# A change to a kernel

A Trainium2 kernel in raw Bass. Each change is traced through the code before it is run; then its result is given, and at the end why.

## The inputs

From the reference program:

~~~python
kernel_name = 'mk_vit_tower_d4_tok_img1024_r4_341d21'
~~~

The reference program's inputs, by name, type and shape:

~~~text
x: float32 [16, 3, 96, 96]
L0_tok_ln1_w: float32 [768]
L0_tok_ln1_b: float32 [768]
L0_tok_lin_w: float32 [768, 256]
L0_tok_lin_b: float32 [256]
L0_tok_ln2_w: float32 [256]
L0_tok_ln2_b: float32 [256]
L0_tok_pos_embedding: float32 [1, 37, 256]
L0_tok_cls_token: float32 [1, 1, 256]
L0_attn_qkv_w: float32 [768, 256]
L0_attn_qkv_b: float32 [768]
L0_attn_proj_w: float32 [256, 256]
L0_attn_proj_b: float32 [256]
L0_attn_rel_pos_emb: float32 [511, 256]
L0_ffn_Ws: float32 [256, 8]
L0_ffn_bs: float32 [8]
L0_ffn_Wg: float32 [8, 256, 688]
L0_ffn_Wu: float32 [8, 256, 688]
L0_ffn_Wd: float32 [8, 688, 256]
L1_attn_Wq: float32 [256, 256]
L1_attn_Wk: float32 [256, 256]
L1_attn_Wv: float32 [256, 256]
L1_attn_Wo: float32 [256, 256]
L1_attn_lq1: float32 [8]
L1_attn_lk1: float32 [8]
L1_attn_lq2: float32 [8]
L1_attn_lk2: float32 [8]
L1_attn_rms_w: float32 [16]
L1_ffn_gate_w: float32 [16, 256]
L1_ffn_expert_bias: float32 [16]
L1_ffn_w1: float32 [16, 256, 256]
L1_ffn_w2: float32 [16, 256, 256]
L1_ffn_w3: float32 [16, 256, 256]
L1_ffn_sw1: float32 [256, 256]
L1_ffn_sw2: float32 [256, 256]
L1_ffn_sw3: float32 [256, 256]
L2_attn_Wq: float32 [256, 1024]
L2_attn_Wk: float32 [256, 1024]
L2_attn_Wv: float32 [256, 1024]
L2_attn_Wo: float32 [1024, 256]
L2_attn_null_k: float32 [1, 16, 1, 64]
L2_attn_null_v: float32 [1, 16, 1, 64]
L2_attn_logit_scale: float32 [16]
L2_ffn_router_weight: float32 [64, 256]
L2_ffn_expert_bias: float32 [64]
L2_ffn_w1: float32 [64, 256, 128]
L2_ffn_w2: float32 [64, 128, 256]
L2_ffn_sw1: float32 [512, 256]
L2_ffn_sw2: float32 [256, 512]
L3_attn_Wq: float32 [256, 256]
L3_attn_Wv: float32 [256, 256]
L3_attn_Wo: float32 [256, 256]
L3_attn_Wg: float32 [256, 256]
L3_attn_beta: float32 [16]
L3_attn_ln_gamma: float32 [256]
L3_attn_ln_beta: float32 [256]
L3_ffn_gate_w: float32 [256, 16]
L3_ffn_gate_b: float32 [16]
L3_ffn_w1: float32 [16, 256, 352]
L3_ffn_b1: float32 [16, 352]
L3_ffn_w3: float32 [16, 256, 352]
L3_ffn_b3: float32 [16, 352]
L3_ffn_w2: float32 [16, 352, 256]
L3_ffn_b2: float32 [16, 256]
L3_ffn_sw1: float32 [256, 704]
L3_ffn_sb1: float32 [704]
L3_ffn_sw3: float32 [256, 704]
L3_ffn_sb3: float32 [704]
L3_ffn_sw2: float32 [704, 256]
L3_ffn_sb2: float32 [256]
~~~

## The kernel

This version passes the check below. Parts that the changes do not touch are left out, as marked.

~~~python
from contextlib import ExitStack
import numpy as np
import concourse.bass as bass
from concourse import mybir
ALU = mybir.AluOpType
ACT = mybir.ActivationFunctionType
AX = mybir.AxisListType
F32 = mybir.dt.float32
F32R = mybir.dt.float32r
P = 128
B, T, D = 16, 37, 256
N = B * T
HN = N // 2
NPAD = 640
TT = NPAD // P
PB = B * (T - 1)
HP = PB // 2
PD = 768
# ... lines 19 to 24 stand in the diff
SENTINEL = -3.0e38
TAKEN = -2.0e38
LAMBDA_INIT = 0.8 - 0.6 * float(np.exp(-0.3 * 12))
RING = 4
CAPACITY = 2 * ((512 * 6 + 63) // 64)
class AttentionPlan:
# ... lines 31 to 40 left out
        self.at = sum(len(a.steps) for a in before)
# ... lines 42 to 47 left out
        self.e, self.k, self.f, self.shared, self.glu, self.bias = e, k, f, shared, glu, bias
# ... lines 49 to 54 left out
        self.width = (6 if glu else 4) * P + (2 if bias else 0)
        self.col = sum(m.e for m in before)
# ... lines 57 to 67 left out
        self.at = sum(2 * m.chunks for m in before)
# ... lines 69 to 78 left out
class NormPlan:
    def __init__(self, n, src, out, after, cols=N, kc=KD, ones="mean_d", w=None, b=None):
        self.n, self.src, self.out, self.after, self.cols = n, src, out, after, cols
        self.kc, self.ones, self.w, self.b = kc, ones, w, b
        self.hc = cols // 2
        self.tiles = [(t, min(P, cols - t * P)) for t in range(TT)]
        self.pieces = [(0, 0, self.hc, 7, 0), (1, self.hc, 3 * P - self.hc, 7, self.hc),
                       (1, 3 * P, cols - 3 * P, 6, P)]
def packed(fields):
    at, out = 0, {}
    for name, width in fields:
        out[name] = (at, width)
# ... lines 91 to 97 stand in the diff
    ("q_b", 2), ("k_b", 2), ("v_b", 2), ("proj_b", 2), ("lambdas", 32), ("rms_w", 1),
    ("null_k", 8), ("null_v", 8), ("logit_scale", 8), ("beta", 2), ("gamma", 2), ("ln_beta", 2),
    ("sb2", 2), ("router_b", E_ALL)])
WEIGHTS_LO, WEIGHTS_LO_W = packed([("lin", PK * D), ("qkv0", KD * 3 * D), ("o0", KD * D),
                                   ("qkv1", KD * 3 * D), ("o1", KD * D)])
WEIGHTS_2, WEIGHTS_2_W = packed([("qkv2", KD * 3 * 1024), ("o2", 8 * D)])
WEIGHTS_3, WEIGHTS_3_W = packed([("qkv3", KD * 3 * D), ("o3", KD * D)])
def vit_tower(nc, ins, out, last_stage=99):
    ctx = ExitStack()
    with ctx:
        sems = {}
        def sem(name):
            if name not in sems:
                sems[name] = ctx.enter_context(nc.semaphore(name))
            return sems[name]
# ... lines 113 to 116 left out
        def spread(ap, axis, n):
            ap = ap.unsqueeze(axis)
            shape = list(ap.shape)
            shape[axis] = n
            return ap.broadcast_to(shape)
        ps = ctx.enter_context(nc.psum_tensor("ps", [P, 8, BANK], F32))
        consts = sb("consts", [P, CONSTS_W])
        vecs = sb("vecs", [P, VECS_W])
        weights = sb("weights", [P, max(WEIGHTS_LO_W, WEIGHTS_2_W, WEIGHTS_3_W)])
# ... lines 126 to 130 left out
        arena = sb("arena", [P, 8 * 2 * B * (T + 1)])
        x_hi, x_lo = (over(n, [P, KD, N], 4 * KD * N * i) for i, n in enumerate(("x_hi", "x_lo")))
        split = {}
        for glu, slots, cols in ((True, 2, 6 * P), (False, 4, 4 * P)):
# ... lines 135 to 142 left out
        scores = sb("scores", [P, 2, H * (T + 1)])
# ... lines 144 to 149 left out
        bias0 = sb("bias0", [P, H, T])
        small = sb("small", [P, 96])
# ... lines 152 to 164 left out
        def const(name):
            at, w = CONSTS[name]
            return consts[:, at:at + w]
        def vec(name, i=0, n=1):
            at = VECS[name][0] + i
            return vecs[:, at:at + n]
        def region(fields, name, k):
            at, w = fields[name]
            return weights[:, at:at + w].rearrange("p (k n) -> p k n", k=k)
        att_w = {0: (region(WEIGHTS_LO, "qkv0", KD), region(WEIGHTS_LO, "o0", KD)),
                 1: (region(WEIGHTS_LO, "qkv1", KD), region(WEIGHTS_LO, "o1", KD)),
                 2: (region(WEIGHTS_2, "qkv2", KD), region(WEIGHTS_2, "o2", 8)),
                 3: (region(WEIGHTS_3, "qkv3", KD), region(WEIGHTS_3, "o3", KD))}
        lin_w = region(WEIGHTS_LO, "lin", PK)
        ident = const("ident")
# ... lines 180 to 186 stand in the diff
        state = arena[:, 3 * KD * N:4 * KD * N].rearrange("p (k n) -> p k n", k=KD)
        gate3 = arena[:, 4 * KD * N:5 * KD * N].rearrange("p (k n) -> p k n", k=KD)
        normed3 = arena[:, 5 * KD * N:6 * KD * N].rearrange("p (k n) -> p k n", k=KD)
        q_all = q_raw[:, :].rearrange("p (m n) -> p m n", m=8)
        act_g = scores[:, 0:2, 0:HN]
        gated_u = scores[:, 0:2, HN:2 * HN]
# ... lines 193 to 202 left out
        def stack_parts(a, p, r, odd):
            S, slot = a.keys, 2 * (p % 2)
            rows = slice(64 * odd, 64 * odd + S)
# ... lines 206 to 209 left out
            img, half = divmod(r, 2)
# ... lines 211 to 222 left out
        gate_rows = {l: nc.dram_tensor(f"gate_rows{l}", [m.whole + H, N], F32, kind="Internal").ap()
                     for l, m in enumerate(MOE)}
        def chunk_walk(eng, m, body):
            for first, count, looped in m.segments:
                if looped:
                    with eng.Fori(0, count // RING) as i:
                        for j in range(RING):
                            body(i * RING + (first + j), first + j, i)
# ... lines 231 to 238 stand in the diff
                norms.append(NormPlan("ema", mixed, normed3, ("mixed", 1), w="gamma", b="ln_beta"))
            norms.append(NormPlan(f"moe{l}", h, xn, (f"h_att{l}", 4)))
        for at, s in enumerate(norms):
            s.index = at
            s.at = 2 * at
            s.cen = q_raw[:, 0:s.kc * s.cols].rearrange("p (k n) -> p k n", k=s.kc)
            s.sq = v_raw[:, 0:s.kc * s.cols].rearrange("p (k n) -> p k n", k=s.kc)
        norm_of = {s.n: s for s in norms}
# ... lines 247 to 261 stand in the diff
                w_in = ins[f"experts{l}"]
                def load_weights(c, place, i):
                    slot = place % RING
                    sp.dma_start(w_ring[:, slot, 0:m.width], w_in[c]).then_inc(sem(f"w_in{slot}"), 16)
                def load_gate(c, place, i):
                    if place < m.whole:
                        slot = place % RING
                        row = gate_rows[l][bass.ds(c, 1), :].broadcast_to([P, N])
                        sp.dma_start(g_ring[:, slot, :], row).then_inc(sem(f"gate_in{slot}"), 16)
                if l >= 1:
                    sp.wait_ge(sem("down_done"), m.at)
# ... lines 273 to 275 left out
                if l == 1:
                    sp.wait_ge(sem("ones_ready"), 1)
                if m.shared_chunks:
                    for s in range(m.shared_chunks):
                        sp.dma_start(gate_rows[l][s:s + 1, :], ones_row[:, :]).then_inc(sem(f"rows_out{l}"), 16)
                        n_rows += 1
                sp.wait_ge(sem("gates_ready"), l + 1)
                for f in range(m.per_expert):
                    at = m.shared_chunks + f * m.e
                    sp.dma_start(gate_rows[l][at:at + m.e, :], gates_t[0:m.e, 0:N]).then_inc(sem(f"rows_out{l}"), 16)
                    n_rows += 1
                sp.wait_ge(sem(f"rows_out{l}"), 16 * n_rows)
                for c in range(RING):
                    load_gate(c, c, 0)
                if m.tails:
                    for e in range(m.e):
                        r = m.tail_rows
                        row = gate_rows[l][m.shared_chunks + e:m.shared_chunks + e + 1, :].broadcast_to([r, N])
                        sp.dma_start(g_tail[e * r:(e + 1) * r, :], row).then_inc(sem(f"tail_in{l}"), 16)
                def stream(c, place, i):
                    if place < RING:
                        return
                    sp.wait_ge(sem("down_done"), m.at + i * (2 * RING) + 2 * (place - RING) + 2)
# ... lines 299 to 301 left out
                if l == 1:
                    sp.dma_start(weights[:, 0:WEIGHTS_2_W], ins["weights_2"]).then_inc(sem("att_w2"), 16)
                if l == 2:
                    sp.dma_start(weights[:, 0:WEIGHTS_3_W], ins["weights_3"]).then_inc(sem("att_w3"), 16)
            final = min(last_stage, 8)
            done = "h_embed" if final == 0 else f"h_{'moe' if final % 2 == 0 else 'att'}{(final - 1) // 2}"
            sp.wait_ge(sem(done), 1 if final == 0 else 4)
            sp.dma_start(out, h[:, :, :]).then_inc(sem("out_stored"), 16)
            sp.wait_ge(sem("out_stored"), 16)
# ... lines 311 to 322 stand in the diff
                    for k in range(s.kc):
                        mm = pe.matmul(ps[0:rows, 6, t:t + 1], s.sq[:, k, t * P:t * P + rows], const(s.ones)[:, 0:1],
                                       start=(k == 0), stop=(k == s.kc - 1))
                mm.then_inc(sem("var"), 1)
                pe.wait_ge(sem("rstd_ready"), s.index + 1)
                for t, rows in s.tiles:
                    bank, col = (7, t * P) if t < 3 else (6, (t - 2) * P)
                    mm = pe.matmul(ps[:, bank, col:col + rows], rstd[0:rows, t:t + 1].broadcast_to([rows, P]),
                                   ident[0:rows, 0:rows], start=True, stop=True)
                    if t in (2, TT - 1):
                        mm.then_inc(sem("rstd_spread"), 1)
            def project(l, w, chunks):
# ... lines 335 to 337 left out
                for m in range(3 * chunks):
                    for t in range(2):
                        if j >= 8:
                            pe.wait_ge(sem(f"proj_out{l}_{j % 2}"), (j - 8) // 2 + 1)
                        for k in range(KD):
                            mm = pe.matmul(ps[:, j % 8, 0:HN], w[:, k, m * P:(m + 1) * P],
                                           xn[:, k, t * HN:(t + 1) * HN], start=(k == 0), stop=(k == KD - 1))
                        mm.then_inc(sem(f"proj{l}"), 1)
                        j += 1
            def attention(l):
# ... lines 348 to 356 left out
                def score(s):
# ... lines 358 to 360 left out
                    for img in range(2):
                        tok = (2 * p + img) * T
                        for m in range(a.chunks):
# ... lines 364 to 366 left out
                            mm = pe.matmul(dst, q_all[:, i * a.chunks + m, tok:tok + 64],
                                           kb[:, m, :, 2 * p + img, :], start=(head % 8 == 0),
                                           stop=(head % 8 + a.hpc == 8), skip_group_check=True)
                    mm.then_inc(sem("score"), 1)
                def stack(p, r):
# ... lines 372 to 374 left out
                    for n in range(4):
                        img, m = divmod(4 * r + n, a.chunks)
                        mm = pe.transpose(ps[0:S, 4, n * P:(n + 1) * P], vv[:, m, 2 * p + img, :], ident)
                    mm.then_inc(sem(f"stack{l}"), 1)
                def turn_out(g):
# ... lines 380 to 385 left out
                    for n in range(a.group):
                        for m in range(a.chunks):
                            dst = ps[:, out_bank[l] + n // 2 + m // 4, (2 * n % 4 + m % 4) * P:(2 * n % 4 + m % 4 + 1) * P]
                            mm = pe.transpose(dst, out_view(l, g * a.group + n)[:, m * P:(m + 1) * P], ident)
                    mm.then_inc(sem("turned"), 1)
                def turn_probs(s):
# ... lines 392 to 397 left out
                    for g in range(8):
                        mm = pe.transpose(ps[:, 2 + g // 4, (g % 4) * P:(g % 4 + 1) * P],
                                          probs[:, s % 2, g * P:(g + 1) * P], ident)
                    mm.then_inc(sem("probs_turned"), 1)
                def values(s, part):
# ... lines 403 to 423 left out
                    if part == a.rounds - 1:
                        mm.then_inc(sem("valued"), 1)
# ... lines 426 to 442 left out
            def output(l, w_o, chunks, src, after):
                pe.wait_ge(sem(after[0]), after[1])
                for t in range(2):
                    for m in range(KD):
                        for k in range(chunks):
                            mm = pe.matmul(ps[:, 4 + 2 * m + t, 0:HN], w_o[:, k, m * P:(m + 1) * P],
                                           src[:, k, t * HN:(t + 1) * HN], start=(k == 0), stop=(k == chunks - 1))
                        mm.then_inc(sem("out_proj"), 1)
            def route(l):
# ... lines 452 to 455 left out
                for t in range(TT):
                    for k in range(KD):
                        mm = pe.matmul(ps[:, 0, t * m.e:(t + 1) * m.e], xn[:, k, t * P:(t + 1) * P],
                                       router_w[:, k, m.col:m.col + m.e], start=(k == 0), stop=(k == KD - 1))
                mm.then_inc(sem("logits"), 1)
                pe.wait_ge(sem("gated"), l + 1)
                for n, src in enumerate([router["gate"], router["hit"]][:2 if l == 2 else 1]):
                    for t in range(TT):
                        mm = pe.transpose(ps[0:m.e, 2 * n + t // 4, (t % 4) * P:(t % 4 + 1) * P],
                                          src[:, t, 0:m.e], ident)
                mm.then_inc(sem("gates_turned"), 1)
            def experts(l):
# ... lines 468 to 477 left out
                def up(place, i, t):
# ... lines 479 to 487 left out
                    for n in range(2 if m.glu else 1):
                        for k in range(KD):
                            cols = slice(t * HN, (t + 1) * HN)
                            mm = split_product(ps[:, bank_of(place, t) + n, 0:HN], (n * KD + k) * P, slot,
                                               x_hi[:, k, cols], x_lo[:, k, cols], k == 0, k == KD - 1)
                    mm.then_inc(sem("up_done"), 1)
                def down(place, i, t):
# ... lines 495 to 497 left out
                    for d in range(KD):
                        mm = split_product(ps[:, 2 * d + t, 0:HN], m.up_cols + d * P, slot, hid_hi[:, hid, :],
                                           hid_lo[:, hid, :], place == 0,
                                           2 * place + t >= total - 2 and not m.bias, skip_group_check=True)
                    mm.then_inc(sem("down_done"), 1)
# ... lines 503 to 513 left out
                    down(u // 2, 0, u % 2)
                if m.bias:
                    for d in range(KD):
                        for t in range(2):
                            mm = pe.matmul(ps[:, 2 * d + t, 0:HN], b2[0:m.e, d * P:(d + 1) * P],
                                           gates_t[0:m.e, t * HN:(t + 1) * HN], start=False, stop=True,
# ... lines 520 to 534 stand in the diff
                    break
                norm(norm_of[f"att{l}"])
                if l < 3:
                    attention(l)
                else:
                    project(3, att_w[3][0], KD)
                    norm(norm_of["ema"])
# ... lines 542 to 548 left out
        def _(act):
            loaded = [0]
            def load_table(func):
                if loaded[0]:
                    act.wait_ge(sem("table_loaded"), loaded[0])
                loaded[0] += 1
# ... lines 555 to 571 stand in the diff
                a = ATT[l]
                S = a.keys
                if l == 0:
                    act.wait_ge(sem("q_bias_scaled"), 1)
                for j in range(0, 6 * a.chunks, 2):
                    kind, m = divmod(j // 2, a.chunks)
# ... lines 578 to 580 left out
                    done = sem(f"proj_out{l}_0")
                    if kind == 0 and l == 0:
                        act.activation(q_all[:, m, 0:HN], src, ACT.Identity, bias=small[:, m:m + 1],
                                       scale=0.25).then_inc(done, 1)
                    elif kind == 0 and l == 1:
# ... lines 586 to 588 left out
                        act.activation(q_all[:, 2 + m, 0:HN], src, ACT.Identity, scale=small[:, 9:10]).then_inc(done, 1)
                    elif kind == 0:
                        if m == 0:
                            act.wait_ge(sem("logit_scale_ready"), 1)
                        act.activation(q_all[:, m, 0:HN], src, ACT.Identity, scale=small[:, 24 + m:25 + m]).then_inc(done, 1)
                    elif kind == 1:
# ... lines 595 to 597 left out
                        bias = vec("k_b", m) if l == 0 else 0.0
                        act.activation(k_view(a, m % 2)[:, 0:B // 2, 0:T], imgs, ACT.Identity, bias=bias).then_inc(done, 1)
                    else:
                        bias = vec("v_b", m) if l == 0 else 0.0
                        act.activation(v_view(a)[:, m, 0:B // 2, 0:T], imgs, ACT.Identity, bias=bias).then_inc(done, 1)
                    if kind == 1:
                        act.wait_ge(sem(f"k_chunk{l}"), m + 1)
                        act.wait_ge(sem(f"proj_out{l}_0"), a.chunks + m + 1)
                        hm = const("head16" if a.dv == 16 else "head64")
                        heads = range(1, a.hpc, 3)
                        for jh in heads:
                            ins_ = act.activation(kblk_view(a)[:, m, jh], k_view(a, m % 2), ACT.Copy, scale=hm[:, jh:jh + 1])
                        ins_.then_inc(sem(f"kblk_chunk_s{l}"), 1)
                def stack_even(p, rounds):
                    for r in rounds:
# ... lines 613 to 616 left out
                        act.activation(dst, src, ACT.Copy).then_inc(sem(f"stacked_even{l}"), 1)
# ... lines 618 to 627 left out
                for s, (p, i) in enumerate(a.steps):
# ... lines 629 to 638 left out
                    act.activation(pt, src[:, :, :, 0:T], ACT.Copy).then_inc(sem("probs_copied"), 1)
# ... lines 640 to 651 left out
            def root_mean_square(g):
                act.wait_ge(sem("mean_square"), g + 1)
                act.activation(rms[:, :], rms[:, :], ACT.Sqrt).then_inc(sem("rms_ready"), 1)
            def copy_out(l, a, g):
                act.wait_ge(sem("turned"), a.groups_at + g + 1)
                for n in range(a.group):
                    p = g * a.group + n
                    bank = out_bank[l] + n // 2
# ... lines 660 to 663 left out
                    ins_ = act.activation(dst, src, ACT.Copy, scale=small[:, 10:11] if l == 1 else 1.0)
                ins_.then_inc(sem("out_copied"), 1)
# ... lines 666 to 674 left out
            def split_weights(l, place, i):
# ... lines 676 to 681 left out
                act.activation(w_hi[:, slot, 0:m.split_cols], w_ring[:, slot, 0:m.split_cols],
                               ACT.Copy).then_inc(sem("w_hi_done"), 1)
            def experts(l):
# ... lines 685 to 687 left out
                def high_part(i, u):
# ... lines 689 to 692 left out
                    act.activation(hid_hi[:, u % m.slots, :], hidden[:, u % 2, :], ACT.Copy).then_inc(sem("hid_hi_done"), 1)
                def body(c, place, i):
                    for t in range(2):
# ... lines 696 to 700 left out
                        bias = w_ring[:, place % RING, 6 * P:6 * P + 1] if m.bias else 0.0
                        bank = 4 + 2 * t if m.glu else 4 + 2 * (place % 2) + t
                        act.activation(act_g[:, t, :], ps[:, bank, 0:HN], func, bias=bias).then_inc(sem("act_done"), 1)
                        if u >= 1:
                            high_part(i, u - 1)
                        if t == 0 and place < m.chunks - 1:
                            split_weights(l, place + 1, i)
# ... lines 708 to 714 stand in the diff
            act.activation(small[:, 32:40], vec("logit_scale", 0, 8), ACT.Exp).then_inc(sem("logit_exp"), 1)
            act.activation(small[:, 40:42], vec("beta", 0, 2), ACT.Sigmoid).then_inc(sem("decay_ready"), 1)
            for l in range(4):
                if last_stage < 2 * l + 1:
                    break
                norm(norm_of[f"att{l}"], ACT.Exp if l < 3 else ACT.Silu)
                if l < 3:
                    attention(l)
                else:
                    for j in range(0, 12, 2):
# ... lines 725 to 727 left out
                        act.activation(dst[:, m, 0:HN], ps[:, j % 8, 0:HN],
                                       ACT.Silu if kind == 2 else ACT.Copy).then_inc(sem("proj_out3_0"), 1)
# ... lines 730 to 737 left out
                for t in range(2):
                    cols = slice(t * HN, (t + 1) * HN)
                    act.wait_ge(sem(f"normed_moe{l}"), t + 1)
                    act.activation(x_hi[:, :, cols], xn[:, :, cols], ACT.Copy).then_inc(sem("x_hi_done"), 1)
                split_weights(l, 0, 0)
                route(l)
                load_table(ACT.Silu if MOE[l].glu else ACT.Gelu_apprx_tanh)
                experts(l)
        @block.gpsimd
        def _(pool):
            pool.memset(xn[:, :, N:NPAD], 0.0).then_inc(sem("xn_pad"), 1)
# ... lines 749 to 756 stand in the diff
                a = ATT[l] if l < 3 else None
                if a:
                    if l:
                        pool.wait_ge(sem(f"h_moe{l - 1}"), 4)
                    pool.memset(v_stack[:, :, :], 0.0).then_inc(sem("att_zeroed"), 1)
                    pool.memset(probs[:, :, :], 0.0).then_inc(sem("att_zeroed"), 1)
                for s in range(len(a.steps) if a else 0):
                    S = a.keys
                    pool.wait_ge(sem("maxed"), a.at + s + 1)
                    sc = scores[:, s % 2, 0:H * S].rearrange("p (h s) -> p h s", h=H)
                    pool.tensor_tensor(sc, sc, spread(row_max[:, s % 2, :], 2, S), ALU.subtract).then_inc(sem("shifted"), 1)
        @block.vector
        def _(dve):
            chain = [0]
            def link(ins_):
# ... lines 772 to 788 stand in the diff
                    dve.wait_ge(sem("rstd_spread"), s.at + t + 1)
                    ins_ = dve.tensor_tensor(s.out[:, :, cols], s.cen[:, :, cols],
                                             spread(ps[:, bank, col:col + width], 1, s.kc), ALU.mult)
                    if s.w:
                        link(ins_)
                        for k in range(s.kc):
                            ins_ = dve.tensor_scalar(s.out[:, k, cols], s.out[:, k, cols], vec(s.w, k), vec(s.b, k),
                                                     ALU.mult, ALU.add)
                    if at != s.hc:
                        ins_.then_inc(sem(done), 1)
            def attention(l):
                a = ATT[l]
                S = a.keys
# ... lines 802 to 804 left out
                ones = v_stack[:, :, 0:H * (a.dv + 1)].rearrange("p i (h d) -> p i h d", h=H)[:, :, :, a.dv]
                dve.tensor_copy(ones, spread(stack_mask(a), 1, 4)).then_inc(sem("stack_ones"), 1)
                if l == 2:
# ... lines 808 to 812 left out
                    dve.tensor_copy(small[:, 92:93], small[:, 24:25]).then_inc(sem("logit_scale_ready"), 1)
                for j in range(1, 6 * a.chunks, 2):
# ... lines 815 to 818 left out
                    done = sem(f"proj_out{l}_1")
                    if kind == 0 and l == 0:
                        dve.tensor_scalar(q_all[:, m, HN:N], src, vec("q_b", m), 0.25, ALU.add, ALU.mult).then_inc(done, 1)
                    elif kind == 0 and l == 1:
                        for i in range(2):
                            ins_ = dve.tensor_scalar(q_all[:, 2 * i + m, HN:N], src, small[:, 8 + i:9 + i], None, ALU.mult)
                        ins_.then_inc(done, 1)
                    elif kind == 0:
                        dve.tensor_scalar(q_all[:, m, HN:N], src, small[:, 24 + m:25 + m], None, ALU.mult).then_inc(done, 1)
                    elif kind == 1:
# ... lines 829 to 832 left out
                        if l == 0:
                            dve.tensor_scalar(dst, imgs, vec("k_b", m), None, ALU.add).then_inc(done, 1)
                        else:
                            dve.tensor_copy(dst, imgs).then_inc(done, 1)
# ... lines 837 to 840 left out
                        hm = const("head16" if a.dv == 16 else "head64")
                        first = True
                        for jh in range(a.hpc):
                            if jh % 3 != 1:
                                ins_ = dve.tensor_scalar(kblk_view(a)[:, m, jh], k_view(a, m % 2), hm[:, jh:jh + 1], None, ALU.mult)
                                if first:
                                    ins_.then_inc(sem(f"k_chunk{l}"), 1)
                                    first = False
# ... lines 849 to 853 left out
                        else:
                            dve.wait_ge(sem(f"k_chunk{l}"), m + 1)
                            dve.tensor_copy(small[:, 94:95], vec("beta")).then_inc(sem(f"kblk_chunk_v{l}"), 1)
                    else:
                        dst = v_view(a)[:, m, B // 2:B, 0:T]
                        if l == 0:
                            dve.tensor_scalar(dst, imgs, vec("v_b", m), None, ALU.add).then_inc(done, 1)
                        else:
                            dve.tensor_copy(dst, imgs).then_inc(done, 1)
                def scored(s):
# ... lines 864 to 868 left out
                    if l == 0:
                        bias = bias0[:, :, :].rearrange("p (b h) s -> p b h s", b=2)
                    else:
                        bias = spread(spread(const("causal37" if S == T else "causal38"), 1, 8), 1, 2)
                    dve.tensor_tensor(dst, src, bias, ALU.add).then_inc(sem("scored"), 1)
                    dve.wait_ge(sem("scored"), a.at + s + 1)
                    dve.tensor_reduce(row_max[:, s % 2, :], scores[:, s % 2, 0:H * S].rearrange("p (h s) -> p h s", h=H),
                                      AX.X, ALU.max).then_inc(sem("maxed"), 1)
# ... lines 877 to 968 left out
            def route(l):
                m = MOE[l]
                E, K = m.e, m.k
# ... lines 972 to 1016 left out
                else:
                    dve.tensor_tensor(gate[:, :, 0:E], raw[:, :, 0:E], hits, ALU.mult).then_inc(sem("gated"), 1)
                if l != 3:
# ... lines 1020 to 1023 left out
                    dve.tensor_tensor(gate[:, :, 0:E], gate[:, :, 0:E], spread(r_small[:, 2, :], 2, E),
                                      ALU.mult).then_inc(sem("gated"), 1)
# ... lines 1026 to 1029 left out
                else:
                    link(dve.tensor_copy(chosen_t[0:E, 0:NPAD], turned(2)))
                    link(dve.tensor_tensor_scan(g_tail[0:E, 0:N], chosen_t[0:E, 0:N], zeros, 0.0, ALU.add, ALU.add))
                    dve.scalar_tensor_tensor(gates_t[0:E, 0:N], g_tail[0:E, 0:N], float(CAPACITY), turned(0)[:, 0:N],
                                             ALU.is_le, ALU.mult).then_inc(sem("gates_ready"), 1)
            def experts(l):
# ... lines 1036 to 1046 left out
                def body(c, place, i):
# ... lines 1048 to 1050 left out
                    for t in range(2):
                        u = 2 * place + t
                        unit = m.at + i * (2 * RING) + u
                        cols = slice(t * HN, (t + 1) * HN)
# ... lines 1055 to 1059 left out
                        if m.glu:
                            if m.bias:
                                ins_ = dve.scalar_tensor_tensor(gated_u[:, t, :], ps[:, 5 + 2 * t, 0:HN],
                                                                w_ring[:, slot, 6 * P + 1:6 * P + 2], gates[:, cols],
                                                                ALU.add, ALU.mult)
                            else:
                                ins_ = dve.tensor_tensor(gated_u[:, t, :], ps[:, 5 + 2 * t, 0:HN], gates[:, cols], ALU.mult)
                            ins_.then_inc(sem("gated_u"), 1)
# ... lines 1068 to 1074 left out
                        dve.tensor_tensor(hidden[:, t, :], act_g[:, t, :], other, ALU.mult).then_inc(sem("hidden_done"), 1)
# ... lines 1076 to 1082 left out
                for t in range(2):
                    dve.wait_ge(sem("down_done"), m.at + 2 * m.chunks - 1 + t)
                    if m.bias:
                        dve.wait_ge(sem(f"biased{l}"), 1)
                    for d in range(KD):
                        cols = slice(t * HN, (t + 1) * HN)
                        src = ps[:, 2 * d + t, 0:HN]
                        if m.bias:
                            ins_ = dve.scalar_tensor_tensor(h[:, d, cols], src, vec("sb2", d), h[:, d, cols], ALU.add, ALU.add)
# ... lines 1092 to 1099 stand in the diff
            dve.tensor_reduce(small[:, 14:16], small[:, 16:32].rearrange("p (a d) -> p a d", a=2), AX.X,
                              ALU.add).then_inc(sem("lambda_sums"), 1)
            dve.tensor_scalar(small[:, 0:2], vec("q_b", 0, 2), 0.25, None, ALU.mult).then_inc(sem("q_bias_scaled"), 1)
# ... lines 1103 to 1123 stand in the diff
            link(dve.tensor_scalar(small[:, 11:12], small[:, 11:12], LAMBDA_INIT, None, ALU.add))
            dve.wait_ge(sem("logit_exp"), 1)
            for n in ("xn_pad", "probs_t_pad", "att_out_pad"):
                dve.wait_ge(sem(n), 1)
            for l in range(4):
# ... lines 1129 to 1138 stand in the diff
                    ema()
                residual(l, "proj_b" if l == 0 else None)
                if last_stage < 2 * l + 2:
                    break
                norm(norm_of[f"moe{l}"], f"normed_moe{l}")
                for t in range(2):
                    cols = slice(t * HN, (t + 1) * HN)
# ... lines 1146 to 1150 left out
def lay_out(x):
    f = {k: np.asarray(v) for k, v in x.items()}
    def cols(v):
        return v.reshape(-1, P).T
    def rows(w):
        return w.reshape(-1, P, w.shape[1]).transpose(1, 0, 2).reshape(P, -1)
    out = {}
    img = f["x"].reshape(B, 3, 6, 16, 6, 16).transpose(3, 5, 1, 0, 2, 4).reshape(PD, PB)
    out["patches"] = img.reshape(PK, P, PB).transpose(1, 0, 2)
    p = np.arange(P)
    c = np.zeros((P, CONSTS_W), np.float32)
    def put(arr, fields, name, val):
        at, w = fields[name]
        arr[:, at:at + w] = np.asarray(val).reshape(-1, w)
    tok = p % 64
    put(c, CONSTS, "ident", np.eye(P))
    put(c, CONSTS, "mean_d", np.full((P, P), 1.0 / D))
    put(c, CONSTS, "mean_pd", np.full((P, P), 1.0 / PD))
# ... lines 1169 to 1174 stand in the diff
        keys = np.arange(s)
        hidden = (keys > tok[:, None]) & (tok[:, None] < T) & (keys < T)
        put(c, CONSTS, f"causal{s}", np.where(hidden, MASKED, 0.0))
    out["consts"] = c
    v = np.zeros((P, VECS_W), np.float32)
    for name, src in (("ln1_w", "L0_tok_ln1_w"), ("ln1_b", "L0_tok_ln1_b"), ("lin_b", "L0_tok_lin_b"),
                      ("ln2_w", "L0_tok_ln2_w"), ("ln2_b", "L0_tok_ln2_b"), ("proj_b", "L0_attn_proj_b"),
# ... lines 1182 to 1185 left out
    for i, n in enumerate(("q_b", "k_b", "v_b")):
        put(v, VECS, n, cols(f["L0_attn_qkv_b"][i * D:(i + 1) * D]))
    lam = np.concatenate([f[f"L1_attn_{n}"] for n in ("lq1", "lk1", "lq2", "lk2")])
    put(v, VECS, "lambdas", np.tile(lam, (P, 1)))
    put(v, VECS, "rms_w", np.tile(f["L1_attn_rms_w"], 8)[:, None])
    put(v, VECS, "null_k", cols(f["L2_attn_null_k"].reshape(-1)))
    put(v, VECS, "null_v", cols(f["L2_attn_null_v"].reshape(-1)))
    put(v, VECS, "logit_scale", cols(np.repeat(f["L2_attn_logit_scale"], 64)))
    put(v, VECS, "beta", cols(np.repeat(f["L3_attn_beta"], 16)))
# ... lines 1195 to 1204 stand in the diff
    out["weights_2"] = np.concatenate(
        [rows(np.concatenate([f["L2_attn_Wq"], f["L2_attn_Wk"], f["L2_attn_Wv"]], 1)), rows(f["L2_attn_Wo"])], 1)
    out["weights_3"] = np.concatenate(
        [rows(np.concatenate([f["L3_attn_Wq"].T, f["L3_attn_Wv"].T, f["L3_attn_Wg"].T], 1)), rows(f["L3_attn_Wo"].T)], 1)
    routers = [f["L0_ffn_Ws"], f["L1_ffn_gate_w"].T, f["L2_ffn_router_weight"].T, f["L3_ffn_gate_w"]]
    out["router_w"] = rows(np.concatenate(routers, 1)).reshape(P, KD, E_ALL)
# ... lines 1211 to 1243 left out
def kernel(**inputs):
# ... lines 1245 to 1248 left out
    ins = {k[3:]: nc.dram_tensor(k, a.shape, mybir.dt.from_np(a.dtype), kind="ExternalInput").ap()
# ... lines 1250 to 1255 left out
~~~

## The check

Each version is built for the chip and then run in the instruction-level simulator with its race detector on. The run must end, and the outputs must be finite and agree with the reference within bounds. A version can fail by a data race, a semaphore race, a deadlock, NaN or inf, wrong values, a read of memory that it has not written, or a refusal by the build. The simulator fills memory that was never written with NaN and refuses most reads of bytes that still belong to an earlier tile.

## Change 1, to the kernel above

~~~diff
--- before.py
+++ after.py
@@ -19,6 +19,7 @@
 PK = PD // P
 KD = D // P
 H = 16
+OFFSETS = 2 * T - 1
 EPS = 1e-5
 BANK = 512
 MASKED = -1.0e30
@@ -91,7 +92,7 @@
         at += width
     return out, at
 CONSTS, CONSTS_W = packed([
-    ("ident", P), ("mean_d", P), ("mean_pd", P), ("eps", 8), ("head16", 8), ("head64", 2), ("sub", 2),
+    ("ident", P), ("mean_d", P), ("mean_pd", P), ("eps", 8), ("head16", 8), ("head64", 2), ("sub", 2), ("shift", 104),
     ("stack37", H), ("stack38", H), ("causal37", T), ("causal38", T + 1)])
 VECS, VECS_W = packed([
     ("ln1_w", 6), ("ln1_b", 6), ("lin_b", 2), ("ln2_w", 2), ("ln2_b", 2), ("cls", 2), ("pos", 2 * T),
@@ -180,7 +181,10 @@
         eps_col = const("eps")[:, 0:1]
         patches = arena[:, 0:PK * PB].rearrange("p (k n) -> p k n", k=PK)
         embed = arena[:, PK * PB:PK * PB + KD * PB].rearrange("p (k n) -> p k n", k=KD)
-        rel = arena[:, 0:H * T * 16].rearrange("p (a d) -> p a d", d=16)
+        rel_at = PK * PB + KD * PB
+        rel = arena[0:OFFSETS, rel_at:rel_at + D]
+        rel_sums = arena[0:OFFSETS, rel_at + D:rel_at + D + H]
+        rstd_rows = scores[:, :, :].rearrange("p i n -> p (i n)")[:, 0:PB]
         mixed = arena[:, 0:KD * N].rearrange("p (k n) -> p k n", k=KD)
         v_flat = arena[:, KD * N:2 * KD * N].rearrange("p (k n) -> p k n", k=KD)
         decay = arena[:, 2 * KD * N:3 * KD * N].rearrange("p (k n) -> p k n", k=KD)
@@ -231,8 +235,8 @@
                 else:
                     for c in range(first, first + count):
                         body(c, c, 0)
-        norms = [NormPlan("patch", patches, patches, ("ln_in_patch", 16), PB, PK, "mean_pd", "ln1_w", "ln1_b"),
-                 NormPlan("embed", embed, embed, ("embed_done", 4), PB, w="ln2_w", b="ln2_b")]
+        norms = [NormPlan("patch", patches, None, ("patches_in", 32), PB, PK, "mean_pd"),
+                 NormPlan("embed", embed, None, ("embed_done", 4), PB)]
         for l in range(4):
             norms.append(NormPlan(f"att{l}", h, xn, ("h_embed", 1) if l == 0 else (f"h_moe{l - 1}", 4)))
             if l == 3:
@@ -247,15 +251,16 @@
         block = ctx.enter_context(nc.Block())
         @block.sync
         def _(sp):
-            sp.dma_start(patches, ins["patches"]).then_inc(sem("ln_in_patch"), 16)
+            sp.dma_start(rel, ins["rel"]).then_inc(sem("rel_in"), 16)
             sp.dma_start(consts[:, :], ins["consts"]).then_inc(sem("consts_in"), 16)
+            for part in (slice(0, PK // 2), slice(PK // 2, PK)):
+                sp.dma_start(patches[:, part, :], ins["patches"][:, part, :]).then_inc(sem("patches_in"), 16)
             sp.dma_start(vecs[:, :], ins["vecs"]).then_inc(sem("vecs_in"), 16)
-            sp.dma_start(weights[:, 0:WEIGHTS_LO_W], ins["weights_lo"]).then_inc(sem("att_w0"), 16)
+            lin_cols = PK * D
+            sp.dma_start(weights[:, 0:lin_cols], ins["weights_lo"][:, 0:lin_cols]).then_inc(sem("lin_w_in"), 16)
+            sp.dma_start(weights[:, lin_cols:WEIGHTS_LO_W], ins["weights_lo"][:, lin_cols:]).then_inc(sem("att_w0"), 16)
             sp.dma_start(router_w[:, :, :], ins["router_w"]).then_inc(sem("router_w_in"), 16)
             sp.dma_start(b2[:, :], ins["b2"]).then_inc(sem("router_w_in"), 16)
-            sp.wait_ge(sem("rel_cleared"), 1)
-            sp.dma_start(rel[0:T], ins["rel"]).then_inc(sem("rel_in"), 16)
-            sp.dma_start(rel[64:64 + T], ins["rel"]).then_inc(sem("rel_in"), 16)
             for l, m in enumerate(MOE):
                 if last_stage < 2 * l + 2:
                     break
@@ -311,12 +316,16 @@
         @block.tensor
         def _(pe):
             def norm(s):
+                means(s)
+                variances(s)
+            def means(s):
                 for t in range(2):
                     pe.wait_ge(sem(s.after[0]), s.after[1] if s.src is not h else max(1, s.after[1] * (t + 1) // 2))
                     for k in range(s.kc):
                         mm = pe.matmul(ps[:, 4 + t, 0:s.hc], const(s.ones), s.src[:, k, t * s.hc:(t + 1) * s.hc],
                                        start=(k == 0), stop=(k == s.kc - 1))
                     mm.then_inc(sem("mean"), 1)
+            def variances(s):
                 for t, rows in s.tiles:
                     if t in (0, 2):
                         pe.wait_ge(sem("square"), s.at + (1 if t == 0 else 2))
@@ -520,15 +529,38 @@
                                            skip_group_check=True)
                     mm.then_inc(sem(f"biased{l}"), 1)
             pe.wait_ge(sem("consts_in"), 16)
-            norm(norm_of["patch"])
-            pe.wait_ge(sem("att_w0"), 16)
-            pe.wait_ge(sem("patches_normed"), 2)
+            pe.wait_ge(sem("rel_summed"), 1)
+            for key in range(T):
+                at = T - 1 - key
+                mm = pe.matmul(ps[0:64, key // 32, key % 32 * H:(key % 32 + 1) * H], const("shift")[0:OFFSETS, at:at + 64],
+                               rel_sums, start=True, stop=True)
+            mm.then_inc(sem("rel_turned"), 1)
+            s = norm_of["patch"]
+            for k in range(PK):
+                if k % (PK // 2) == 0:
+                    pe.wait_ge(sem("patches_in"), 16 * (k // (PK // 2) + 1))
+                for t in range(2):
+                    mm = pe.matmul(ps[:, 4 + t, 0:s.hc], const(s.ones), s.src[:, k, t * s.hc:(t + 1) * s.hc],
+                                   start=(k == 0), stop=(k == PK - 1))
+                    if k == PK - 1:
+                        mm.then_inc(sem("mean"), 1)
+            pe.wait_ge(sem("lin_w_in"), 16)
+            pe.wait_ge(sem("vecs_in"), 16)
             for m in range(KD):
-                for t in range(2):
+                for k in range(PK):
+                    mm = pe.matmul(ps[:, 7, m:m + 1], lin_w[:, k, m * P:(m + 1) * P], vec("ln1_b", k),
+                                   start=(k == 0), stop=(k == PK - 1))
+            mm.then_inc(sem("bias_embedded"), 1)
+            pe.wait_ge(sem("bias0_ready"), 2)
+            pe.wait_ge(sem("lin_w_scaled"), 1)
+            for t in range(2):
+                pe.wait_ge(sem("centred"), t + 1)
+                for m in range(KD):
                     for k in range(PK):
                         mm = pe.matmul(ps[:, 2 * m + t, 0:HP], lin_w[:, k, m * P:(m + 1) * P],
-                                       patches[:, k, t * HP:(t + 1) * HP], start=(k == 0), stop=(k == PK - 1))
-                    mm.then_inc(sem("embedded"), 1)
+                                       s.cen[:, k, t * HP:(t + 1) * HP], start=(k == 0), stop=(k == PK - 1))
+            mm.then_inc(sem("embedded"), 1)
+            variances(s)
             norm(norm_of["embed"])
             for l in range(4):
                 if last_stage < 2 * l + 1:
@@ -555,17 +587,21 @@
                 act.activation(act_scratch[:, :], ident[:, 0:1], func).then_inc(sem("table_loaded"), 1)
             def norm(s, after=None):
                 load_table(ACT.Sqrt)
+                squares(s)
+                deviations(s)
+                if after is not None:
+                    load_table(after)
+            def squares(s):
                 for t in range(2):
                     act.wait_ge(sem("centred"), s.at + t + 1)
                     cols = slice(t * s.hc, (t + 1) * s.hc)
                     act.activation(s.sq[:, :, cols], s.cen[:, :, cols], ACT.Square).then_inc(sem("square"), 1)
+            def deviations(s):
                 act.wait_ge(sem("var"), s.index + 1)
                 rows = s.tiles[-1][1]
                 act.activation(std[:, 0:TT - 1], ps[:, 6, 0:TT - 1], ACT.Sqrt, bias=eps_col)
                 act.activation(std[0:rows, TT - 1:TT], ps[0:rows, 6, TT - 1:TT], ACT.Sqrt,
                                bias=eps_col[0:rows]).then_inc(sem("std"), 1)
-                if after is not None:
-                    load_table(after)
             def from_proj(l, j):
                 act.wait_ge(sem(f"proj{l}"), j + 1)
             def attention(l):
@@ -708,7 +744,24 @@
                 chunk_walk(act, m, body)
                 high_part(0, 2 * m.chunks - 1)
             act.wait_ge(sem("consts_in"), 16)
-            norm(norm_of["patch"])
+            load_table(ACT.Sqrt)
+            act.wait_ge(sem("bias_embedded"), 1)
+            act.wait_ge(sem("vecs_in"), 16)
+            for k in range(PK):
+                ins_ = act.activation(lin_w[:, k, :], lin_w[:, k, :], ACT.Copy, scale=vec("ln1_w", k))
+            ins_.then_inc(sem("lin_w_scaled"), 1)
+            s = norm_of["patch"]
+            squares(s)
+            deviations(s)
+            for n, (t, at, width, bank, col) in enumerate(s.pieces):
+                act.wait_ge(sem("rstd_spread"), t + 1)
+                act.activation(rstd_rows[:, at:at + width], ps[:, bank, col:col + width], ACT.Copy).then_inc(sem("rstd_out"), 1)
+            for n in range(2 * KD):
+                t, m = divmod(n, KD)
+                act.wait_ge(sem("embed_scaled"), n + 1)
+                act.wait_ge(sem("lin_bias_ready"), 1)
+                part = embed[:, m, t * HP:(t + 1) * HP]
+                act.activation(part, part, ACT.Identity, bias=small[:, 44 + m:45 + m]).then_inc(sem("embed_done"), 1)
             norm(norm_of["embed"], ACT.Exp)
             act.wait_ge(sem("lambda_sums"), 1)
             act.activation(small[:, 12:14], small[:, 14:16], ACT.Exp).then_inc(sem("lambda_exp"), 1)
@@ -749,8 +802,6 @@
             pool.memset(ones_row[:, :], 1.0).then_inc(sem("ones_ready"), 1)
             pool.memset(probs_t[:, :], 1.0).then_inc(sem("probs_t_pad"), 1)
             pool.memset(att_out[:, :], 0.0).then_inc(sem("att_out_pad"), 1)
-            pool.wait_ge(sem("h_embed"), 1)
-            pool.memset(arena[:, 0:H * T * 16], 0.0).then_inc(sem("rel_cleared"), 1)
             for l in range(4):
                 if last_stage < 2 * l + 1:
                     break
@@ -772,17 +823,21 @@
                 chain[0] += 1
                 ins_.then_inc(sem("vector_chain"), 1)
                 dve.wait_ge(sem("vector_chain"), chain[0])
-            def norm(s, done):
+            def centre(s):
                 dve.wait_ge(sem(s.after[0]), s.after[1])
                 for t in range(2):
                     cols = slice(t * s.hc, (t + 1) * s.hc)
                     dve.wait_ge(sem("mean"), s.at + t + 1)
                     dve.tensor_tensor(s.cen[:, :, cols], s.src[:, :, cols], spread(ps[:, 4 + t, 0:s.hc], 1, s.kc),
                                       ALU.subtract).then_inc(sem("centred"), 1)
+            def reciprocals(s):
                 rows = s.tiles[-1][1]
                 dve.wait_ge(sem("std"), s.index + 1)
                 dve.reciprocal(rstd[:, 0:TT - 1], std[:, 0:TT - 1])
                 dve.reciprocal(rstd[0:rows, TT - 1:TT], std[0:rows, TT - 1:TT]).then_inc(sem("rstd_ready"), 1)
+            def norm(s, done):
+                centre(s)
+                reciprocals(s)
                 dve.wait_ge(sem("centred"), s.at + 2)
                 for t, at, width, bank, col in s.pieces:
                     cols = slice(at, at + width)
@@ -1092,8 +1147,19 @@
                         else:
                             ins_ = dve.tensor_tensor(h[:, d, cols], src, h[:, d, cols], ALU.add)
                         ins_.then_inc(sem(f"h_moe{l}"), 1)
+            dve.wait_ge(sem("rel_in"), 16)
+            dve.tensor_reduce(rel_sums, rel.rearrange("p (h d) -> p h d", h=H), AX.X, ALU.add).then_inc(sem("rel_summed"), 1)
+            dve.wait_ge(sem("consts_in"), 16)
+            dve.wait_ge(sem("rel_turned"), 1)
+            for img in range(2):
+                rows = slice(64 * img, 64 * img + 64)
+                for first, n in ((0, 32), (32, T - 32)):
+                    causal = spread(const("causal37")[rows, first:first + n], 2, H)
+                    ins_ = dve.tensor_tensor(bias0[rows, :, first:first + n].rearrange("p h t -> p t h"),
+                                             ps[0:64, first // 32, 0:n * H].rearrange("p (t h) -> p t h", h=H),
+                                             causal, ALU.add)
+                ins_.then_inc(sem("bias0_ready"), 1)
             dve.wait_ge(sem("vecs_in"), 16)
-            dve.wait_ge(sem("consts_in"), 16)
             link(dve.memset(small[:, :], 0.0))
             lam = vec("lambdas", 0, 32).rearrange("p (a b d) -> p a b d", a=2, b=2)
             link(dve.tensor_tensor(small[:, 16:32].rearrange("p (a d) -> p a d", a=2), lam[:, :, 0, :], lam[:, :, 1, :], ALU.mult))
@@ -1103,21 +1169,41 @@
             dve.tensor_scalar(small[:, 10:11], vec("rms_w"), 1.0 - LAMBDA_INIT, None, ALU.mult)
             dve.tensor_scalar(small[:, 8:10], const("sub"), float(8) ** -0.5, None, ALU.mult).then_inc(sem("sub_scaled"), 1)
             dve.wait_ge(sem("sub_scaled"), 1)
-            norm(norm_of["patch"], "patches_normed")
-            for m in range(KD):
-                for t in range(2):
-                    dve.wait_ge(sem("embedded"), 2 * m + t + 1)
-                    dve.tensor_scalar(embed[:, m, t * HP:(t + 1) * HP], ps[:, 2 * m + t, 0:HP], vec("lin_b", m), None,
-                                      ALU.add).then_inc(sem("embed_done"), 1)
-            norm(norm_of["embed"], "embed_normed")
-            dve.wait_ge(sem("embed_normed"), 2)
+            s = norm_of["patch"]
+            centre(s)
+            dve.wait_ge(sem("bias_embedded"), 1)
+            dve.tensor_tensor(small[:, 44:46], ps[:, 7, 0:KD], vec("lin_b", 0, KD), ALU.add).then_inc(sem("lin_bias_ready"), 1)
+            dve.wait_ge(sem("lin_bias_ready"), 1)
             pos = vec("pos", 0, 2 * T).rearrange("p (k t) -> p k t", k=KD)
             for m in range(KD):
-                hm = h[:, m, :].rearrange("p (b t) -> p b t", b=B)
-                dve.tensor_tensor(hm[:, :, 1:T], embed[:, m, :].rearrange("p (b t) -> p b t", b=B),
-                                  spread(pos[:, m, 1:T], 1, B), ALU.add)
+                first = h[:, m, :].rearrange("p (b t) -> p b t", b=B)[:, :, 0:1]
                 link(dve.tensor_tensor(small[:, 4 + m:5 + m], vec("cls", m), pos[:, m, 0:1], ALU.add))
-                link(dve.tensor_copy(hm[:, :, 0:1], spread(small[:, 4 + m:5 + m], 1, B)))
+                dve.tensor_copy(first, spread(small[:, 4 + m:5 + m], 1, B))
+                link(dve.tensor_scalar(pos[:, m, :], pos[:, m, :], vec("ln2_b", m), None, ALU.add))
+            reciprocals(s)
+            dve.wait_ge(sem("embedded"), 1)
+            for t in range(2):
+                dve.wait_ge(sem("rstd_out"), 2 * t + 1)
+                for m in range(KD):
+                    cols = slice(t * HP, (t + 1) * HP)
+                    dve.tensor_tensor(embed[:, m, cols], ps[:, 2 * m + t, 0:HP], rstd_rows[:, cols],
+                                      ALU.mult).then_inc(sem("embed_scaled"), 1)
+            s = norm_of["embed"]
+            centre(s)
+            reciprocals(s)
+            dve.wait_ge(sem("centred"), s.at + 2)
+            for t, at, width, bank, col in s.pieces:
+                dve.wait_ge(sem("rstd_spread"), s.at + t + 1)
+                for m in range(KD):
+                    cols = slice(at, at + width)
+                    ins_ = dve.scalar_tensor_tensor(embed[:, m, cols], s.cen[:, m, cols], vec("ln2_w", m),
+                                                    ps[:, bank, col:col + width], ALU.mult, ALU.mult)
+            link(ins_)
+            for m in range(KD):
+                ins_ = dve.tensor_tensor(h[:, m, :].rearrange("p (b t) -> p b t", b=B)[:, :, 1:T],
+                                         embed[:, m, :].rearrange("p (b t) -> p b t", b=B),
+                                         spread(pos[:, m, 1:T], 1, B), ALU.add)
+            link(ins_)
             dve.tensor_copy(small[:, 87:88], vec("beta")).then_inc(sem("h_embed"), 1)
             dve.wait_ge(sem("lambda_exp"), 1)
             link(dve.tensor_tensor(small[:, 11:12], small[:, 12:13], small[:, 13:14], ALU.subtract))
@@ -1129,10 +1215,6 @@
                 if last_stage < 2 * l + 1:
                     break
                 norm(norm_of[f"att{l}"], f"normed_att{l}")
-                if l == 0:
-                    dve.wait_ge(sem("rel_in"), 32)
-                    link(dve.tensor_reduce(bias0[:, :, :].rearrange("p h t -> p (h t)"), rel, AX.X, ALU.add))
-                    link(dve.tensor_tensor(bias0[:, :, :], bias0[:, :, :], spread(const("causal37"), 1, H), ALU.add))
                 if l < 3:
                     attention(l)
                 else:
@@ -1169,6 +1251,7 @@
     put(c, CONSTS, "eps", np.full((P, 8), EPS))
     put(c, CONSTS, "head16", p[:, None] // 16 == np.arange(8))
     put(c, CONSTS, "head64", p[:, None] // 64 == np.arange(2))
+    put(c, CONSTS, "shift", p[:, None] == np.arange(104))
     put(c, CONSTS, "sub", p[:, None] // 8 % 2 == np.arange(2))
     for s in (T, T + 1):
         put(c, CONSTS, f"stack{s}", (p[:, None] // 64 == np.arange(H) % 2) & (tok[:, None] < s))
@@ -1195,10 +1278,7 @@
     biases = [f["L0_ffn_bs"], f["L1_ffn_expert_bias"], f["L2_ffn_expert_bias"], f["L3_ffn_gate_b"]]
     put(v, VECS, "router_b", np.tile(np.concatenate(biases), (P, 1)))
     out["vecs"] = v
-    t = np.arange(T)
-    back = (t[:, None] - t[None, :]) + 255
-    rel = f["L0_attn_rel_pos_emb"].reshape(511, H, 16)[back]
-    out["rel"] = rel.transpose(0, 2, 1, 3).reshape(T, H * T, 16)
+    out["rel"] = f["L0_attn_rel_pos_emb"][255 - (T - 1):255 + T]
     out["weights_lo"] = np.concatenate(
         [rows(f["L0_tok_lin_w"]), rows(f["L0_attn_qkv_w"].T), rows(f["L0_attn_proj_w"].T),
          rows(np.concatenate([f["L1_attn_Wq"], f["L1_attn_Wk"], f["L1_attn_Wv"]], 1)), rows(f["L1_attn_Wo"])], 1)
~~~

### Trace

1. Hunks in order.
- `OFFSETS` = 73. `consts` gains `shift`, 104 columns.
- `rel` becomes `arena[0:73, 4608:4864]`, `rel_sums` becomes 4864:4880, and `rstd_rows` aliases `scores` 0:576.
- The patch and embed norms lose their outputs. The patch norm now waits on `patches_in` 32.
- Sync: `rel` loads first, patches load in two halves on `patches_in`, and the weights split into `lin_w_in` and `att_w0`.
- Tensor: `norm` splits into `means` and `variances`. 37 bias matmuls use banks 0/1, patch means 4/5, the folded bias bank 7, and the embedding banks 0 to 3.
- Scalar: `norm` is split; `lin_w` is scaled in place; rstd copies and the embed bias are added.
- Pool: the wait on `h_embed` and the arena memset go.
- Vector: `norm` is split, `bias0` is built early, `small[:, 44:46]` is used, `pos` absorbs `ln2_b`, and the embed scaling is new. The old rel block goes.
- Host: `shift` and the new `rel`.

2. Does the bias table give the right entry? For key 0 `at` = 36, for key 20 `at` = 16, for key 36 `at` = 0. The output row i picks `rel_sums[at + i]`, and host row `219 + 36 - key + i` is `255 + i - key`, the same as the old `back`. The last slice ends at column 100 of 104. Row i = 63 with key 0 asks for offset 99, where `shift[0:73, 99]` is all zero, so the bias is a finite 0. The reduction over 16 elements per head matches the old one.

3. PSUM for the bias: key 31 ends at column 512 of bank 0, key 32 starts bank 1, and key 36 ends at column 80. Every matmul has `start=True`. The Trainium skill's page on PSUM says this clears the written bits and not the data, and nothing accumulates here, so earlier columns survive. Vector waits `rel_turned`, and the tensor queue reuses banks 0/1 only behind `pe.wait_ge(sem("bias0_ready"), 2)`. Both image halves are covered by that 2.

4. Are the `bias0` operands legal? One input is PSUM partitions 0:64. The other is SBUF rows 0:64 or 64:128, and the output rows match the latter. Only one input is in PSUM and only one in SBUF, so the two-SBUF-input quadrant hazard does not arise. Shapes are [64, 32, 16] and [64, 5, 16] on both sides.

5. Arena room: patches end at 3456, embed at 4608, sums at 4880, of 9728. Could the early Pool memsets overlap `rel`? Before the change, Pool cleared arena 0:9472 after setting `probs_t`, whose values had to persist, so it lies outside that range, and `att_out` likely does too.

6. Patches. Sync runs, for `part` 0:3 then 3:6, `sp.dma_start(patches[:, part, :], ...).then_inc(sem("patches_in"), 16)` twice with no wait between them. The tensor queue at k = 0 runs `pe.wait_ge(sem("patches_in"), 16 * (k // (PK // 2) + 1))`, a wait for 16, and then reads `s.src[:, 0, ...]`. At k = 3 it waits for 32. Can 16 be met without the first half landed? Both transfers are in flight and share the count. The Trainium skill's DMA page says each transfer's 16 counts up to sixteen engines that finish independently and that two transfers in flight on one semaphore can fill each other's count, even on one queue. With 8 increments from the first and 8 from the second, the wait passes while partitions of k = 0..2 are still being written. No other wait for the first half stands before the k = 0 read: `consts_in` precedes the patches in issue order, and `rel_summed` depends only on `rel_in`. The wait for 16 is therefore open to different increments.

7. Do the other consumers suffer? Vector's `centre` waits 32, the total, so it is sound. The kernel elsewhere keeps streams apart (`w_in{slot}`, `gate_in{slot}`) or waits a full total (`rows_out{l}` with `16 * n_rows`). The partial wait is new with this change.

8. Folded bias: matmuls into bank 7 columns 0 and 1 follow `lin_w_in` and `vecs_in` and read unscaled `lin_w`. Scalar scales `lin_w` only after `bias_embedded`, and the embedding waits `lin_w_scaled`. Bank 7 is next written by the rstd spread, behind `rstd_ready`, which Vector issues after reading bank 7 and waiting on `lin_bias_ready`. The algebra W(w·cen)·rstd + W·b + lin_b equals the old result.

9. Embedding: t outer, m inner, banks 0, 2, 1, 3, each behind `centred` t+1. One `embedded` on the last matmul suffices because matmuls complete in program order. The next centring overwrites `q_raw` after Vector waited `embedded`, and after `std`, which follows Scalar's squares and the variance matmuls.

10. Rstd pieces: columns 0:288 need spread 1; 288:384 and 384:576 need spread 2. Copies raise `rstd_out` to 1, 2, 3. Vector waits `2 * t + 1` = 1, then 3. Every column is written before it is read. Scalar adds the bias at `embed_scaled` 1..4 in the same t, m order; `embed_done` reaches 4.

11. `pos`: `cls + pos[0]` is linked before `pos` gains `ln2_b`, so token 0 stays free of it, and the other tokens receive it once. The final add is linked before `h_embed`.

12. Is there a cycle? rel, `rel_summed`, `rel_turned`, `bias0_ready`; then mean, `centred`, `square`, `var`, `std`, `rstd_ready`, spread, `rstd_out`, `embed_scaled`, `embed_done`. Each engine's code meets these in that order, except that the tensor queue raises `mean` before it waits for `bias0_ready`, which Vector raises before it waits for `mean`, and `bias_embedded` needs only loads, so the start cannot deadlock.

13. The tensor queue's printed wait on `att_w0` is gone, and `qkv0` now arrives under that name. Lines 335 to 337 at the head of `project` are left out, so whether the wait is repeated there cannot be read. The removed arena memset cleared 0:9472. The printed key writes fill 0:T for both image halves, and layer 0's 37 keys leave no padding that needed the zeros.

14. Weighing: arithmetic, banks and wait order elsewhere hold. The one printed fault is the wait for 16 on `patches_in`, which two unordered DMAs can satisfy, and it is met at the start of the patch means. A checker for semaphore races should report that wait. If it treats the two transfers as ordered, the version would likely pass. The forecast is a semaphore race.

Verdict before the run: it fails with a semaphore race (chance of passing: 27 in 100).

### Result

The version failed with a semaphore race.

~~~text
SemaphoreRace: PE (I-581) waits for semaphore $102 patches_in >= 16, which can be met by SP (I-64) (incremented it to 16) and also by SP (I-65) (incremented it to 32): on hardware the wait may pass after either.
~~~

## Trying a fix

Step 6 found this fault. In the message, PE's I-581 is the wait for `patches_in` >= 16 at k = 0, and SP's I-64 and I-65 are the two half loads whose increments end at 16 and 32. A repair must give each half its own count.

~~~diff
--- before.py
+++ after.py
@@ -236,5 +236,5 @@
                     for c in range(first, first + count):
                         body(c, c, 0)
-        norms = [NormPlan("patch", patches, None, ("patches_in", 32), PB, PK, "mean_pd"),
+        norms = [NormPlan("patch", patches, None, ("patches_in1", 16), PB, PK, "mean_pd"),
                  NormPlan("embed", embed, None, ("embed_done", 4), PB)]
         for l in range(4):
@@ -254,6 +254,6 @@
             sp.dma_start(rel, ins["rel"]).then_inc(sem("rel_in"), 16)
             sp.dma_start(consts[:, :], ins["consts"]).then_inc(sem("consts_in"), 16)
-            for part in (slice(0, PK // 2), slice(PK // 2, PK)):
-                sp.dma_start(patches[:, part, :], ins["patches"][:, part, :]).then_inc(sem("patches_in"), 16)
+            for n, part in enumerate((slice(0, PK // 2), slice(PK // 2, PK))):
+                sp.dma_start(patches[:, part, :], ins["patches"][:, part, :]).then_inc(sem(f"patches_in{n}"), 16)
             sp.dma_start(vecs[:, :], ins["vecs"]).then_inc(sem("vecs_in"), 16)
             lin_cols = PK * D
@@ -539,5 +539,5 @@
             for k in range(PK):
                 if k % (PK // 2) == 0:
-                    pe.wait_ge(sem("patches_in"), 16 * (k // (PK // 2) + 1))
+                    pe.wait_ge(sem(f"patches_in{k // (PK // 2)}"), 16)
                 for t in range(2):
                     mm = pe.matmul(ps[:, 4 + t, 0:s.hc], const(s.ones), s.src[:, k, t * s.hc:(t + 1) * s.hc],
@@ -1171,4 +1171,5 @@
             dve.wait_ge(sem("sub_scaled"), 1)
             s = norm_of["patch"]
+            dve.wait_ge(sem("patches_in0"), 16)
             centre(s)
             dve.wait_ge(sem("bias_embedded"), 1)
~~~

Each half now has one DMA on one semaphore, so 16 on it means that exactly that half has landed. Vector waits for both halves before it centres. The patch adds one semaphore, a small risk to the total. A larger risk is a fault hidden behind the first: the left-out wait on `att_w0` in `project`, and the Pool memsets of `v_stack` and `probs`, which no longer follow `h_embed`. Neither shows a definite conflict in the printed lines, so a pass is likely. Chance of passing: 83 in 100.

The patched version passed the check.

The run confirms that one count per half closes the reported race, and that no other fault shows in the simulator; the patched version was not run on a chip. The patch cures the fault and keeps the early start on the first half. The forecast's "must give each half its own count" is too strict: a wait for the full 32 at k = 0 would also close the race, at the price of that early start (not run). Vector's added wait on `patches_in0` is redundant, since `centre` subtracts only after `mean`. The forecast's wait on `att_w0` in `project` is a guess at left-out lines.

## Why change 1 failed

The rule comes from the message, and the Trainium skill's DMA page gives its ground: a transfer's 16 is the sum of increments from engines that finish independently, so a wait below the total of two transfers in flight does not prove that either one has landed. Before the change a single transfer filled `ln_in_patch`, and its full 16 covered every patch.

By that page a chip can be harmed: the means could be taken over patches that have not landed (not run).

The trace in hindsight. The forecast before the first run was right. Step 6 decided it, and its 8 + 8 example recounts to 16. Step 12 has one false phrase, "`bias_embedded` needs only loads": its matmuls also queue behind `pe.wait_ge(sem("rel_summed"), 1)`, which needs Vector's reduction. That reduction waits only for `rel_in`, so no cycle follows.

The result settles step 14's doubt whether the checker treats the two transfers as ordered: it does not. Step 13 found `att_w0` unreadable because the head of `project` is left out, and its remark on the removed memset rested partly on unprinted views. The patched version leaves both alone and passes in the simulator.

To carry over. When one load is split into several DMAs so that work can start on the first part, and they are issued with no wait between them, check that no wait for less than the full total shares a semaphore with a later transfer that may be in flight. If a consumer then waits only on the last part's semaphore, check that the earlier part is covered too.
